# A change to a kernel

A Trainium2 kernel in raw Bass. Each change is traced through the code before it is run; then its result is given, and at the end why.

## The inputs

From the reference program:

~~~python
kernel_name = 'mk_lm_tower_d1_tok_ids1024_r4_07c82b'
~~~

The reference program's inputs, by name, type and shape:

~~~text
x: int32 [2, 1024]
L0_tok_W: float32 [50257, 256]
L0_attn_wqkv: float32 [256, 3072]
L0_attn_wo: float32 [1024, 256]
L0_ffn_router_w: float32 [8, 256]
L0_ffn_gate_w: float32 [8, 704, 256]
L0_ffn_up_w: float32 [8, 704, 256]
L0_ffn_down_w: float32 [8, 256, 704]
~~~

## The kernel

This version passes the check below. Parts that the changes do not touch are left out, as marked.

~~~python
from contextlib import ExitStack
import numpy as np
import concourse.bass as bass
from concourse import mybir
ALU = mybir.AluOpType
ACT = mybir.ActivationFunctionType
AX = mybir.AxisListType
F32 = mybir.dt.float32
F16 = mybir.dt.float16
BF16 = mybir.dt.bfloat16
I32 = mybir.dt.int32
U32 = mybir.dt.uint32
P = 128
B, S, DM = 2, 1024, 256
H, D = 16, 64
E, FF, TOPK = 8, 704, 2
T = B * S
NT = T // P
BT = S // P
KC = DM // P
NP_ = H // 2
NU = B * NP_
FC = -(-FF // P)
FH = FF // 2
SLOT_TILES = TOPK * T // P + E - 1
EPS = 1e-5
W_SCALE = 64.0
M_SCALE = 64.0
NEG = -1.0e10
PIECES = []
# ... lines 31 to 36 left out
PCOLS = _col
NPC = len(PIECES)
SLOTS = 2 * NPC
RING = 4
MPIECES = [(qt, hh, hf, min(512, (qt + 1) * P - 512 * hf))
           for qt in range(BT) for hh in range(2) for hf in range(1 if qt < 4 else 2)]
NMP = len(MPIECES)
MAX_AT = {5: (0, 1), 7: (2, 3), 9: (4, 5), 11: (6, 7)}
MAX_AT.update({13 + i: (8 + 2 * i, 9 + 2 * i) for i in range(8)})
MAX_ROWS_AT = 22
VALUES_AT = {9: (0, (0, 1, 2, 3)), 15: (0, (4,)), 16: (0, (5,)), 17: (0, (6,)), 18: (0, (7,)),
             20: (1, (0, 1, 2, 3)), 23: (1, (4,))}
CONTEXT_AT = {0: 0, 2: 1}
OUTPUT_AT = {1: 0, 2: 1, 3: 2, 4: 3}
Q_AT = [0, 5 * D]
K_AT = [2 * D, 7 * D]
HALVES = 10 * D
TP_USES = BT + 1 + 2
SIDE_USES = NMP + BT // 2
def project_at(s):
    return s // 2 if s % 2 == 0 and 0 <= s // 2 < BT else None
def pack_at(s):
    return (s - 3) // 2 if s % 2 == 1 and 0 <= (s - 3) // 2 < BT else None
def first(n):
    return isinstance(n, int) and n == 0
def before_pack(n, t):
    return t if first(n) else TP_USES * n - 2 + t
def before_maxima(n):
    return before_pack(n, BT)
def before_context(n, g):
    return (TP_USES * n + 2 * (BT + 1) if not (isinstance(n, int) and n == NU - 1) else TP_USES * n + BT + 1) + g
def before_max(n, i):
    return i if first(n) else SIDE_USES * n - BT // 2 + i
def before_output(n, j):
    return (SIDE_USES * n + NMP + (NMP if not (isinstance(n, int) and n == NU - 1) else 0)) + j
def program(nc, ids, emb, wqkv, wo, router, gate, up, down, rope_c, rope_s, out):
    xs = nc.dram_tensor("slot_x", (SLOT_TILES * P, DM), F32).ap()
    ys = nc.dram_tensor("slot_y", (SLOT_TILES * P, DM), F32).ap()
    top = ExitStack()
    with top:
        def sbt(ctx, name, shape, dt):
            return ctx.enter_context(nc.sbuf_tensor(name, shape, dt))
        def sem(ctx, name):
            return ctx.enter_context(nc.semaphore(name))
# ... lines 81 to 87 left out
        banks = [top.enter_context(nc.psum_tensor(f"bank{i}", [P, 512], F32)) for i in range(8)]
# ... lines 89 to 92 left out
def layernorm_stats(nc, dve, act_ready, act_done, stat_done, h, norm):
    stats, mv, veps, std, rstd = norm
    for t in range(NT):
        nc.vector.bn_stats(stats[:, t % 2, :], h[:, t, :]).then_inc(stat_done, 1)
        dve.wait_ge(stat_done, 2 * t + 1)
        nc.vector.bn_aggr(mv[:, t, :], stats[:, t % 2, :]).then_inc(stat_done, 1)
    dve.wait_ge(stat_done, 2 * NT)
    nc.vector.tensor_scalar(veps[:], mv[:, :, 1], EPS, None, ALU.add).then_inc(act_ready, 1)
    dve.wait_ge(act_done, 1)
    nc.vector.reciprocal(rstd[:], std[:]).then_inc(stat_done, 1)
    dve.wait_ge(stat_done, 2 * NT + 1)
def attention(nc, sbt, sem, h, ident, norm, banks, ids, emb, wqkv, wo, rope_c, rope_s, xs):
    stats, mv, veps, std, rstd = norm
    ctx = ExitStack()
    with ctx:
        def sb(name, shape, dt):
            return sbt(ctx, name, shape, dt)
        def sm(name):
            return sem(ctx, name)
# ... lines 112 to 120 left out
        xT = sb("xT", [P, 2, KC, T], F16)
# ... lines 122 to 142 left out
        w32 = probs[:, :, :].rearrange("p a c -> p (a c)")[:, 0:KC * NP_ * 384]
# ... lines 144 to 164 left out
        max_ready, y_ready, side_free = sm("max_ready"), sm("y_ready"), sm("side_free")
# ... lines 166 to 170 left out
        def _(sp):
            sp.dma_start(ids_sb[:], ids).then_inc(s_ids, 16)
            sp.dma_start(w32, wqkv).then_inc(s_wqkv, 16)
            sp.dma_start(rc[:, :, :, :].rearrange("p t a d -> p (t a d)"), rope_c).then_inc(s_rope_tab, 16)
            sp.dma_start(rs[:, :, :, :].rearrange("p t a d -> p (t a d)"), rope_s).then_inc(s_rope_tab, 16)
            sp.dma_start(wo_sb[:, :, :].rearrange("p u n -> p (u n)"), wo).then_inc(s_wo, 16)
            sp.wait_ge(s_zero, 1)
            sp.dma_start(xs.rearrange("(p r) d -> p r d", r=SLOT_TILES),
                         zeros[:, :].unsqueeze(1).to_broadcast([P, SLOT_TILES, DM])).then_inc(s_fill, 16)
            def max_row(n, b):
                sp.wait_ge(tp_free, before_maxima(n) + 1)
                for hh in range(2):
                    sp.dma_start(aug[64:65, b, hh, :],
                                 mT[8 * hh:8 * hh + 8, :]).then_inc(mrow_ready, 16)
            max_row(0, 0)
            with sp.Fori(0, NP_ - 1) as p:
                max_row(2 * p + 1, 1)
                max_row(2 * p + 2, 0)
            max_row(NU - 1, 1)
            sp.wait_ge(s_fill, 16)
        @block.gpsimd
        def _(pool):
            nc.gpsimd.memset(zeros[:], 0.0).then_inc(s_zero, 1)
            pool.wait_ge(s_ids, 16)
            for t in range(NT):
                nc.gpsimd.indirect_dma_start(
                    out=h[:, t, :], out_offset=None, in_=emb,
                    in_offset=bass.IndirectOffsetOnAxis(ap=ids_sb[:, t:t + 1], axis=0)).then_inc(s_emb, 16)
            nc.gpsimd.memset(ident[:], 0.0).then_inc(s_c, 1)
            nc.gpsimd.memset(maskf[:], 0.0).then_inc(s_c, 1)
            pool.wait_ge(s_c, 2)
            nc.gpsimd.affine_select(out=ident[:], in_=ident[:], compare_op=ALU.not_equal, fill=1.0, base=0,
                                    pattern=[[-1, P]], channel_multiplier=1).then_inc(s_c, 1)
            nc.gpsimd.affine_select(out=maskf[:, 0, :], in_=maskf[:, 0, :], compare_op=ALU.is_ge, fill=NEG, base=0,
                                    pattern=[[-1, P]], channel_multiplier=1).then_inc(s_c, 1)
            nc.gpsimd.affine_select(out=maskf[:, 1, :], in_=maskf[:, 1, :], compare_op=ALU.is_ge, fill=NEG, base=0,
                                    pattern=[[1, P]], channel_multiplier=-1).then_inc(s_c, 1)
            pool.wait_ge(s_c, 5)
            nc.gpsimd.tensor_copy(ident16[:], ident[:]).then_inc(s_const, 1)
            nc.gpsimd.tensor_copy(identb[:], ident[:]).then_inc(s_const, 1)
            nc.gpsimd.tensor_copy(mask_q[:], maskf[:, 0, :]).then_inc(s_const, 1)
            nc.gpsimd.tensor_copy(mask_k[:], maskf[:, 1, :]).then_inc(s_const, 1)
            pool.sem_inc(s_xlo, 4)
            with pool.Fori(0, NT // 4) as g:
                for j in range(4):
                    pool.wait_ge(s_xhi, 4 * g + j + 1)
                    nc.gpsimd.tensor_tensor(x16[:, j, 1, :], xn[:, j, :], x16[:, j, 0, :],
                                            ALU.subtract).then_inc(s_xlo, 1)
            def low_halves(n, s):
                kt, q, w, c = PIECES[s % NPC]
                pool.wait_ge(st_free, 2 + SLOTS * n + s + 1)
                nc.gpsimd.tensor_tensor(p16[1][:, s // NPC, c:c + w], p32[:, s % RING, 0:w],
                                        p16[0][:, s // NPC, c:c + w], ALU.subtract).then_inc(plo_done, 1)
            pool.sem_inc(plo_done, RING)
            with pool.Fori(0, NU) as n:
                for s in range(SLOTS):
                    low_halves(n, s)
# ... lines 228 to 243 left out
            def value_high(n, b, t):
                act.wait_ge(rope_terms, 2 * (BT * n + t) + 2)
                nc.scalar.activation(v[:, 0, b, t, :, 0:D],
                                     qkv_ps[t % 2][:, 256:384].rearrange("p (h d) -> p h d", h=2),
                                     ACT.Copy).then_inc(vhi_ready, 1)
            def keys_twice(n, t):
                act.wait_ge(hi_ready, BT * n + t + 1)
                k = halves[:, t % 2].rearrange("p (a c) -> p a c", a=2)
                nc.scalar.activation(k[:, :, K_AT[0] + D:K_AT[0] + 2 * D], k[:, :, K_AT[0]:K_AT[0] + D],
                                     ACT.Copy).then_inc(twice_ready, 1)
            def stacks(n, b, t):
                act.wait_ge(pack_tp, BT * n + t + 1)
                nc.scalar.activation(stack[:, b, :, t * P:(t + 1) * P],
                                     tp16[:, 0:512].rearrange("p (a t) -> p a t", a=4), ACT.Copy)
                nc.scalar.activation(aug[0:64, b, :, t * P:(t + 1) * P],
                                     tp16[0:64, 256:768].rearrange("p (a t) -> p a t", a=4),
                                     ACT.Copy).then_inc(tp_free, 1)
            def exps(n, s):
                kt, q, w, c = PIECES[s % NPC]
                act.wait_ge(st_ready, SLOTS * n + s + 1)
                act.wait_ge(plo_done, SLOTS * n + s + 1)
                nc.scalar.activation(p32[:, s % RING, 0:w], st_ps[s % 2][:, 0:w], ACT.Exp)
                nc.scalar.activation(p16[0][:, s // NPC, c:c + w], st_ps[s % 2][:, 0:w],
                                     ACT.Exp).then_inc(st_free, 1)
            def maxima(n):
                act.wait_ge(max_tp, n + 1)
                nc.scalar.activation(mT[:], tp16[0:16, 0:P], ACT.Copy).then_inc(tp_free, 1)
            def context(n, g):
                act.wait_ge(ctx_tp, 2 * n + g + 1)
                nc.scalar.activation(cT[:, g, :], tp_ps[:, :], ACT.Copy).then_inc(tp_free, 1)
# ... lines 274 to 315 left out
            def project(n, p, b, t):
                i = BT * n + t
                if not (isinstance(i, int) and i < 2):
                    pe.wait_ge(qkv_free, i - 1)
                tok = S * b + P * t
                for kc in range(KC):
                    for a, c in ((0, 0), (0, 1), (1, 0)):
                        mm = nc.tensor.matmul(qkv_ps[t % 2][:, 0:384], xT[:, a, kc, tok:tok + P],
                                              w16[:, c, kc, bass.ds(p, 1), :].rearrange("p o c -> p (o c)"),
                                              start=(kc == 0 and a == 0 and c == 0), stop=(kc == KC - 1 and a == 1))
                mm.then_inc(qkv_ready, 1)
# ... lines 327 to 353 left out
            def max_rows(n):
                pe.wait_ge(m16_ready, n + 1)
                pe.wait_ge(tp_free, before_maxima(n))
                nc.tensor.transpose(tp16[0:16, 0:P], m16[:], ident16[:]).then_inc(max_tp, 1)
            def scores(n, b, s):
                kt, q, w, c = PIECES[s % NPC]
                hh = s // NPC
                pe.wait_ge(st_free, SLOTS * n + s + 1)
                ps = st_ps[s % 2]
                nc.tensor.matmul(ps[:, 0:w], stack[:, b, hh, kt * P:(kt + 1) * P], stack[:, b, 2 + hh, q:q + w],
                                 start=True, stop=False)
                mm = nc.tensor.matmul(ps[:, 0:w], aug[0:65, b, 2 + hh, kt * P:(kt + 1) * P],
                                      aug[0:65, b, hh, q:q + w], start=False, stop=(q != kt * P))
                if q == kt * P:
                    mm = nc.tensor.matmul(ps[:, 0:P], identb[:], mask_k[:], start=False, stop=True)
                mm.then_inc(st_ready, 1)
# ... lines 370 to 385 left out
            def context(n, g):
                pe.wait_ge(ctx_free, 1 + 4 * n + 3 + g)
                pe.wait_ge(tp_free, before_context(n, g))
                for i in range(4):
                    mm = nc.tensor.transpose(tp_ps[:, i * P:(i + 1) * P],
                                             cx[:, 4 * g + i].rearrange("p h d -> p (h d)"), ident[:])
                mm.then_inc(ctx_tp, 1)
            def output(n, p, j):
                if j % 2 == 0:
                    pe.wait_ge(tp_free, before_context(n, j // 2) + 1)
                pe.wait_ge(side_free, before_output(n, j) - 1)
                for i in range(2):
                    t = 2 * j + i
                    mm = nc.tensor.matmul(side_ps[j % 2][:, i * DM:(i + 1) * DM],
                                          cT[:, t // 4, (t % 4) * P:(t % 4 + 1) * P],
                                          wo_sb[:, bass.ds(p, 1), :].rearrange("p o c -> p (o c)"),
                                          start=True, stop=True)
                mm.then_inc(y_ready, 1)
# ... lines 404 to 447 left out
        def _(dve):
# ... lines 449 to 455 left out
            with dve.Fori(0, NT // 4) as g:
                for j in range(4):
                    t = 4 * g + j
                    dve.wait_ge(s_xlo, t + 1)
                    nc.vector.tensor_scalar(xn[:, j, :], h[:, bass.ds(t, 1), :].rearrange("p o c -> p (o c)"),
                                            mv[:, bass.ds(t, 1), 0], rstd[:, bass.ds(t, 1)],
                                            ALU.subtract, ALU.mult).then_inc(s_xn, 1)
            dve.wait_ge(s_whi, 1)
            nc.vector.scalar_tensor_tensor(w16lo, w32, W_SCALE, w16hi, ALU.mult, ALU.subtract).then_inc(s_wlo, 1)
            dve.wait_ge(s_rope_tab, 32)
            def rope_products(n, t):
                i = t % 2
                ps = qkv_ps[i]
                dve.wait_ge(qkv_ready, BT * n + t + 1)
                qk = ps[:, 0:256].rearrange("p (a d) -> p a d", a=4)
                nc.vector.tensor_tensor(rope_a[:, i], qk, rc[:, t], ALU.mult).then_inc(rope_terms, 1)
                swapped = bass.AP(ps, D // 2, [[512, P], [D, 4], [-(D // 2), 2], [1, D // 2]])
                nc.vector.tensor_tensor(rope_b[:, i].rearrange("p a (s d) -> p a s d", s=2), swapped,
                                        rs[:, t].rearrange("p a (s d) -> p a s d", s=2),
                                        ALU.mult).then_inc(rope_terms, 1)
            def rope_sum(n, t):
                i = t % 2
                dve.wait_ge(rope_terms, 2 * (BT * n + t) + 2)
                nc.vector.tensor_tensor(roped[:, i], rope_a[:, i], rope_b[:, i], ALU.add).then_inc(roped_ready, 1)
            def places(t, low):
                return bass.AP(halves, HALVES * (t % 2) + D * low,
                               [[2 * HALVES, P], [K_AT[0] + D * low, 2], [5 * D, 2], [1, D]])
            def rotated(t):
                return roped[:, t % 2].rearrange("p (a h) d -> p a h d", a=2)
            def high(n, t):
                g = BT * n + t
                dve.wait_ge(roped_ready, g + 1)
                if not (isinstance(g, int) and g < 2):
                    dve.wait_ge(pack_tp, g - 1)
                nc.vector.tensor_copy(places(t, 0), rotated(t)).then_inc(hi_ready, 1)
            def low(n, t):
                dve.wait_ge(hi_ready, BT * n + t + 1)
                nc.vector.tensor_tensor(places(t, 1), rotated(t), places(t, 0), ALU.subtract).then_inc(lo_ready, 1)
            def value_low(n, b, t):
                dve.wait_ge(vhi_ready, BT * n + t + 1)
                nc.vector.tensor_tensor(v[:, 1, b, t, :, 0:D],
                                        qkv_ps[t % 2][:, 256:384].rearrange("p (h d) -> p h d", h=2),
                                        v[:, 0, b, t, :, 0:D], ALU.subtract).then_inc(qkv_free, 1)
            def maximum(n, i):
                qt, hh, hf, w = MPIECES[i]
                dve.wait_ge(max_ready, NMP * n + i + 1)
                nc.vector.reduce_max(mx[:, hf, 8 * hh + qt:8 * hh + qt + 1], side_ps[i % 2][:, 0:w],
                                     AX.X).then_inc(side_free, 1)
            def negate(n):
                dve.wait_ge(side_free, before_max(n, NMP))
                nc.vector.tensor_scalar(mneg[:], mx[:], -1.0 / M_SCALE, None, ALU.mult).then_inc(mneg_ready, 1)
                dve.wait_ge(mneg_ready, n + 1)
                nc.vector.tensor_tensor(m16[:], mneg[:, 0, :], mneg[:, 1, :], ALU.min).then_inc(m16_ready, 1)
            def normalize(n, hh, g):
                i = 4 * n + 2 * hh + g
                acc = ctx_ps[:, 0:260].rearrange("p (q d) -> p q d", q=4)
                dve.wait_ge(pv_ready, i + 1)
                nc.vector.reciprocal(rsum[:], acc[:, :, D]).then_inc(rsum_ready, 1)
                dve.wait_ge(rsum_ready, i + 1)
                nc.vector.tensor_tensor(cx[:, 4 * g:4 * g + 4, hh, :], acc[:, :, 0:D],
                                        rsum[:, :].unsqueeze(2).to_broadcast([P, 4, D]),
                                        ALU.mult).then_inc(ctx_free, 1)
            def residual(n, b, j):
                dve.wait_ge(y_ready, 4 * n + j + 1)
                rows = h[:, BT * b + 2 * j:BT * b + 2 * j + 2, :]
                nc.vector.tensor_tensor(rows, side_ps[j % 2][:, :].rearrange("p (t c) -> p t c", t=2), rows,
                                        ALU.add).then_inc(side_free, 1)
# ... lines 523 to 567 left out
def experts(nc, sbt, sem, h, ident, norm, banks, router, gate, up, down, xs, ys, out):
    stats, mv, veps, std, rstd = norm
    ctx = ExitStack()
    with ctx:
        pos = sbt(ctx, "pos", [P, TOPK, NT], I32)
        gates = sbt(ctx, "gates", [P, NT, 8], F32)
        tile_expert = sbt(ctx, "tile_expert", [1, SLOT_TILES], I32)
        gate_sb = sbt(ctx, "gate_sb", [P, E, KC, FF], F32)
        up_sb = sbt(ctx, "up_sb", [P, E, KC, FF], F32)
        down_sb = sbt(ctx, "down_sb", [P, E, FC, DM], F32)
        weights_in = sem(ctx, "weights_in")
        tail_zero = sem(ctx, "tail_zero")
        with ExitStack() as c:
            route(nc, c, sbt, sem, h, ident, norm, banks, router, gate, up, down, xs,
                  pos, gates, tile_expert, gate_sb, up_sb, down_sb, weights_in, tail_zero)
        with ExitStack() as c:
            feed_forward(nc, c, sbt, sem, ident, banks, xs, ys, tile_expert, gate_sb, up_sb, down_sb,
                         weights_in, tail_zero)
        with ExitStack() as c:
            combine(nc, c, sbt, sem, h, ys, pos, gates, out)
def route(nc, ctx, sbt, sem, h, ident, norm, banks, router, gate, up, down, xs,
          pos, gates, tile_expert, gate_sb, up_sb, down_sb, weights_in, tail_zero):
    stats, mv, veps, std, rstd = norm
    def sb(name, shape, dt):
        return sbt(ctx, name, shape, dt)
    def sm(name):
        return sem(ctx, name)
    xn = sb("xn2", [P, NT, DM], F32)
    xT = sb("xT2", [P, 2, KC, P], F32)
# ... lines 597 to 608 left out
    before = sb("before", [P, P], F32)
# ... lines 610 to 616 left out
    tiles = sb("tiles", [P, E], F32)
# ... lines 618 to 620 left out
    posf = sb("posf", [P, TOPK, NT], F32)
    past = sb("past", [1, SLOT_TILES, E], F32)
    texp = sb("texp", [1, SLOT_TILES], F32)
    c_made, c_sel = sm("c_made"), sm("c_sel")
    r_in = sm("r_in")
    stat, var, root = sm("stat"), sm("var"), sm("root")
    xn_ready, xtp, xt_ready, lg_ready = sm("xn_ready2"), sm("xtp2"), sm("xt_ready2"), sm("lg_ready2")
    sh_ready, ex_ready = sm("sh_ready"), sm("ex_ready")
    chosen_ready, ranks_ready, step_done, pos_ready = sm("chosen_ready"), sm("ranks_ready"), sm("step_done"), sm("pos_ready")
    scattered = sm("scattered")
    block = ctx.enter_context(nc.Block())
    @block.sync
    def _(sp):
        sp.dma_start(router_sb[:, :, :].rearrange("p k e -> p (k e)"), router).then_inc(r_in, 16)
        for e in range(E):
            sp.dma_start(gate_sb[:, e].rearrange("p k f -> p (k f)"), gate[e]).then_inc(weights_in, 16)
            sp.dma_start(up_sb[:, e].rearrange("p k f -> p (k f)"), up[e]).then_inc(weights_in, 16)
            sp.dma_start(down_sb[:, e, 0:FF // P, :],
                         down[e, 0:FF // P * P, :].rearrange("(c p) d -> p c d", p=P)).then_inc(weights_in, 16)
            sp.dma_start(down_sb[0:FF % P, e, FC - 1, :], down[e, FF // P * P:FF, :]).then_inc(weights_in, 16)
    @block.gpsimd
    def _(pool):
        nc.gpsimd.memset(down_sb[FF % P:P, :, FC - 1, :], 0.0).then_inc(tail_zero, 1)
        pool.wait_ge(tail_zero, 1)
        nc.gpsimd.iota(iota_e[:], pattern=[[1, E]], base=0, channel_multiplier=0,
                       allow_small_or_imprecise_dtypes=True).then_inc(c_made, 1)
        nc.gpsimd.iota(iota_t[:], pattern=[[1, SLOT_TILES]], base=0, channel_multiplier=0,
                       allow_small_or_imprecise_dtypes=True).then_inc(c_made, 1)
        nc.gpsimd.memset(ones[:], 1.0).then_inc(c_sel, 1)
        pool.wait_ge(c_sel, 1)
        nc.gpsimd.affine_select(out=before[:], in_=ones[:], compare_op=ALU.is_gt, fill=0.0, base=0,
                                pattern=[[1, P]], channel_multiplier=-1).then_inc(c_made, 1)
        pool.wait_ge(pos_ready, 1)
        for k in range(TOPK):
            for t in range(NT):
                nc.gpsimd.indirect_dma_start(
                    out=xs, out_offset=bass.IndirectOffsetOnAxis(ap=pos[:, k, t:t + 1], axis=0),
                    in_=xn[:, t, :], in_offset=None).then_inc(scattered, 16)
        pool.wait_ge(scattered, 16 * TOPK * NT)
    @block.scalar
    def _(act):
        act.wait_ge(var, 1)
        nc.scalar.activation(std[:], veps[:], ACT.Sqrt).then_inc(root, 1)
        for t in range(NT):
            act.wait_ge(xtp, t + 1)
            nc.scalar.activation(xT[:, t % 2].rearrange("p k t -> p (k t)"), banks[t % 2][:, 0:KC * P],
                                 ACT.Copy).then_inc(xt_ready, 1)
        act.wait_ge(sh_ready, 1)
        nc.scalar.activation(expd[:], shifted[:], ACT.Exp).then_inc(ex_ready, 1)
    @block.tensor
    def _(pe):
        pe.wait_ge(r_in, 16)
        def logit(t):
            pe.wait_ge(xt_ready, t + 1)
            for kc in range(KC):
                mm = nc.tensor.matmul(banks[2][:, t * E:(t + 1) * E], xT[:, t % 2, kc, :], router_sb[:, kc, :],
                                      start=(kc == 0), stop=(kc == KC - 1))
            mm.then_inc(lg_ready, 1)
        for t in range(NT):
            pe.wait_ge(xn_ready, t + 1)
            if t >= 2:
                pe.wait_ge(xt_ready, t - 1)
            for kc in range(KC):
                mm = nc.tensor.transpose(banks[t % 2][:, kc * P:(kc + 1) * P], xn[:, t, kc * P:(kc + 1) * P], ident[:])
            mm.then_inc(xtp, 1)
            if t >= 1:
                logit(t - 1)
        logit(NT - 1)
        pe.wait_ge(chosen_ready, 1)
        pe.wait_ge(c_made, 3)
        flat = chosen[:, :, :].rearrange("p t e -> p (t e)")
        nc.tensor.matmul(banks[3][:, 0:NT * E], before[:], flat, start=True, stop=True)
        nc.tensor.matmul(banks[4][:, 0:NT * E], ones[:], flat, start=True, stop=True).then_inc(ranks_ready, 1)
    @block.vector
    def _(dve):
        done = [0]
        def step(ins):
            done[0] += 1
            ins.then_inc(step_done, 1)
            dve.wait_ge(step_done, done[0])
        layernorm_stats(nc, dve, var, root, stat, h, norm)
        for t in range(NT):
            nc.vector.tensor_scalar(xn[:, t, :], h[:, t, :], mv[:, t, 0:1], rstd[:, t:t + 1],
                                    ALU.subtract, ALU.mult).then_inc(xn_ready, 1)
        dve.wait_ge(lg_ready, NT)
        step(nc.vector.tensor_copy(logits[:, :, :].rearrange("p t e -> p (t e)"), banks[2][:, 0:NT * E]))
        step(nc.vector.reduce_max(rmax[:], logits[:], AX.X))
        nc.vector.tensor_tensor(shifted[:], logits[:], rmax[:, :].unsqueeze(2).to_broadcast([P, NT, E]),
                                ALU.subtract).then_inc(sh_ready, 1)
        dve.wait_ge(ex_ready, 1)
        step(nc.vector.reduce_sum(total[:], expd[:], AX.X))
# ... lines 712 to 751 left out
        step(nc.vector.reduce_sum(posf[:], picked[:], AX.X))
        nc.vector.tensor_copy(pos[:], posf[:]).then_inc(pos_ready, 1)
        step(nc.vector.tensor_tensor(past[:], iota_t[:, :].unsqueeze(2).to_broadcast([1, SLOT_TILES, E]),
                                     ecum[0:1, ea].unsqueeze(1).to_broadcast([1, SLOT_TILES, E]), ALU.is_ge))
        step(nc.vector.reduce_sum(texp[:], past[:], AX.X))
        step(nc.vector.tensor_scalar(tile_expert[:], texp[:], float(E - 1), None, ALU.min))
def feed_forward(nc, ctx, sbt, sem, ident, banks, xs, ys, tile_expert, gate_sb, up_sb, down_sb,
                 weights_in, tail_zero):
    def sb(name, shape, dt):
        return sbt(ctx, name, shape, dt)
    def sm(name):
        return sem(ctx, name)
    x_in = sb("x_in", [P, 2, DM], F32)
    xT = sb("xT3", [P, 2, KC, P], F32)
    sg = sb("sg", [P, FF], F32)
    hh = sb("hh", [P, FC * P], F32)
    hT = sb("hT", [P, FC, P], F32)
    y_sb = sb("y_sb", [P, 2, DM], F32)
    x_loaded = [sm("x_loaded0"), sm("x_loaded1")]
    y_stored = [sm("y_stored0"), sm("y_stored1")]
    pad_zero, xt_tp, xt_ready = sm("pad_zero"), sm("xt_tp"), sm("xt_ready")
    g_ready, u_ready, sg_ready, hh_ready = sm("g_ready"), sm("u_ready"), sm("sg_ready"), sm("hh_ready")
    ht_tp, ht_ready, y_ready, y_free = sm("ht_tp"), sm("ht_ready"), sm("y_ready3"), sm("y_free3")
    xt_ps = banks[0]
    y_ps = banks[1]
    ht_ps = banks[2:4]
    g_ps = banks[4:6]
    u_ps = banks[6:8]
    n_loops = (SLOT_TILES - 1) // 2
    assert SLOT_TILES == 2 * n_loops + 1
    block = ctx.enter_context(nc.Block())
    @block.sync
    def _(sp):
        def load(j, b):
            sp.dma_start(x_in[:, b, :], xs[bass.ds(j * P, P), :]).then_inc(x_loaded[b], 16)
        def store(j, b):
            sp.wait_ge(y_free, j + 2)
            sp.dma_start(ys[bass.ds(j * P, P), :], y_sb[:, b, :]).then_inc(y_stored[b], 16)
        sp.sem_inc(y_stored[0], 16)
        sp.sem_inc(y_stored[1], 16)
        load(0, 0)
        load(1, 1)
        with sp.Fori(0, n_loops - 1) as i:
            for b in range(2):
                j = 2 * i + b
                sp.wait_ge(xt_tp, j + 1)
                load(j + 2, b)
                store(j, b)
        sp.wait_ge(xt_tp, SLOT_TILES - 2)
        load(SLOT_TILES - 1, 0)
        for j in range(SLOT_TILES - 3, SLOT_TILES):
            store(j, j % 2)
        sp.wait_ge(y_stored[0], 16 + 16 * (n_loops + 1))
        sp.wait_ge(y_stored[1], 16 + 16 * n_loops)
    @block.scalar
    def _(act):
        def silu(j):
            act.wait_ge(g_ready, j + 1)
            for c in range(2):
                last = nc.scalar.activation(sg[:, c * FH:(c + 1) * FH], g_ps[c][:, 0:FH], ACT.Silu)
            last.then_inc(sg_ready, 1)
        def hidden_copy(j):
            act.wait_ge(ht_tp, j + 1)
            nc.scalar.activation(hT[:, 0:4, :].rearrange("p c t -> p (c t)"), ht_ps[0][:, :], ACT.Copy)
            nc.scalar.activation(hT[:, 4:FC, :].rearrange("p c t -> p (c t)"), ht_ps[1][:, 0:(FC - 4) * P],
                                 ACT.Copy).then_inc(ht_ready, 1)
        silu(0)
        with act.Fori(0, n_loops) as i:
            for b in range(2):
                j = 2 * i + 1 + b
                hidden_copy(j - 1)
                silu(j)
        hidden_copy(SLOT_TILES - 1)
    @block.vector
    def _(dve):
        def x_copy(j, b):
            dve.wait_ge(xt_tp, j + 1)
            nc.vector.tensor_copy(xT[:, b].rearrange("p k t -> p (k t)"), xt_ps[:, 0:KC * P]).then_inc(xt_ready, 1)
        def gated(j):
            dve.wait_ge(sg_ready, j + 1)
            dve.wait_ge(u_ready, j + 1)
            for c in range(2):
                last = nc.vector.tensor_tensor(hh[:, c * FH:(c + 1) * FH], u_ps[c][:, 0:FH],
                                               sg[:, c * FH:(c + 1) * FH], ALU.mult)
            last.then_inc(hh_ready, 1)
        def y_copy(j, b):
            dve.wait_ge(y_ready, j + 1)
            dve.wait_ge(y_stored[b], 16 * (j // 2 + 1) if isinstance(j, int) else 16 * y_index[0] + 16)
            nc.vector.tensor_copy(y_sb[:, b, :], y_ps[:, 0:DM]).then_inc(y_free, 1)
        y_index = [0]
        nc.vector.memset(hh[:, FF:FC * P], 0.0).then_inc(pad_zero, 1)
        dve.sem_inc(y_free, 1)
        x_copy(0, 0)
        gated(0)
        with dve.Fori(0, n_loops) as i:
            y_index[0] = i
            for b in range(2):
                j = 2 * i + 1 + b
                x_copy(j, 1 - b)
                gated(j)
                y_copy(j - 1, b)
        y_copy(SLOT_TILES - 1, 0)
    @block.tensor
    def _(pe):
        pe.wait_ge(weights_in, 16 * 4 * E)
        pe.wait_ge(tail_zero, 1)
        pe.wait_ge(pad_zero, 1)
        def x_transpose(j, b, i):
            pe.wait_ge(x_loaded[b], 16 * (i + 1))
            if not isinstance(j, int):
                pe.wait_ge(xt_ready, j)
            for kc in range(KC):
                mm = nc.tensor.transpose(xt_ps[:, kc * P:(kc + 1) * P], x_in[:, b, kc * P:(kc + 1) * P], ident[:])
            mm.then_inc(xt_tp, 1)
        def gate_up(j, b):
            e = nc.tensor.value_load(tile_expert[0:1, bass.ds(j, 1)], min_val=0, max_val=E - 1)
            pe.wait_ge(xt_ready, j + 1)
            for w, ps, ready in ((gate_sb, g_ps, g_ready), (up_sb, u_ps, u_ready)):
                for c in range(2):
                    for kc in range(KC):
                        mm = nc.tensor.matmul(ps[c][:, 0:FH], xT[:, b, kc, :],
                                              w[:, bass.ds(e, 1), kc, c * FH:(c + 1) * FH].rearrange("p o f -> p (o f)"),
                                              start=(kc == 0), stop=(kc == KC - 1))
                mm.then_inc(ready, 1)
            return e
        def hidden_transpose(j):
            pe.wait_ge(hh_ready, j + 1)
            for c in range(FC):
                mm = nc.tensor.transpose(ht_ps[c // 4][:, (c % 4) * P:(c % 4 + 1) * P], hh[:, c * P:(c + 1) * P], ident[:])
            mm.then_inc(ht_tp, 1)
        def down_proj(j):
            e = nc.tensor.value_load(tile_expert[0:1, bass.ds(j, 1)], min_val=0, max_val=E - 1)
            pe.wait_ge(ht_ready, j + 1)
            pe.wait_ge(y_free, j + 1)
            for c in range(FC):
                mm = nc.tensor.matmul(y_ps[:, 0:DM], hT[:, c, :],
                                      down_sb[:, bass.ds(e, 1), c, :].rearrange("p o d -> p (o d)"),
                                      start=(c == 0), stop=(c == FC - 1))
            mm.then_inc(y_ready, 1)
        x_transpose(0, 0, 0)
        gate_up(0, 0)
        with pe.Fori(0, n_loops) as i:
            for b in range(2):
                j = 2 * i + 1 + b
                x_transpose(j, 1 - b, i + b)
                hidden_transpose(j - 1)
                gate_up(j, 1 - b)
                down_proj(j - 1)
        hidden_transpose(SLOT_TILES - 1)
        down_proj(SLOT_TILES - 1)
def combine(nc, ctx, sbt, sem, h, ys, pos, gates, out):
    RING = 4
    y = sbt(ctx, "y_pair", [P, RING, TOPK, DM], F32)
    y_in = [sem(ctx, f"y_in{r}") for r in range(RING)]
    added, first, stored = sem(ctx, "added"), sem(ctx, "first"), sem(ctx, "stored")
    block = ctx.enter_context(nc.Block())
    @block.gpsimd
    def _(pool):
        for t in range(NT):
            if t >= RING:
                pool.wait_ge(added, t - RING + 1)
            for k in range(TOPK):
                nc.gpsimd.indirect_dma_start(
                    out=y[:, t % RING, k, :], out_offset=None, in_=ys,
                    in_offset=bass.IndirectOffsetOnAxis(ap=pos[:, k, t:t + 1], axis=0)).then_inc(y_in[t % RING], 16)
    @block.vector
    def _(dve):
        for t in range(NT):
            dve.wait_ge(y_in[t % RING], 32 * (t // RING + 1))
            nc.vector.scalar_tensor_tensor(h[:, t, :], y[:, t % RING, 0, :], gates[:, t, 0:1], h[:, t, :],
                                           ALU.mult, ALU.add).then_inc(first, 1)
            dve.wait_ge(first, t + 1)
            nc.vector.scalar_tensor_tensor(h[:, t, :], y[:, t % RING, 1, :], gates[:, t, 1:2], h[:, t, :],
                                           ALU.mult, ALU.add).then_inc(added, 1)
    @block.sync
    def _(sp):
        for t in range(NT):
            sp.wait_ge(added, t + 1)
            sp.dma_start(out[t * P:(t + 1) * P, :], h[:, t, :]).then_inc(stored, 16)
        sp.wait_ge(stored, 16 * NT)
def rope_tables():
    half = D // 2
    fraction = (np.float32(2.0) * np.arange(half, dtype=np.float32) / np.float32(D)).astype(np.float32)
    timescale = (np.float32(10000.0) ** fraction).astype(np.float32)
    angle = (np.arange(S, dtype=np.float32)[:, None] / timescale).astype(np.float32)
    sin, cos = np.sin(angle), np.cos(angle)
    scale = np.array([D ** -0.5, D ** -0.5, 1.0, 1.0], np.float32) / np.float32(W_SCALE)
    def lay(a):
        a = (a[:, None, :] * scale[None, :, None]).astype(np.float32)
        return np.ascontiguousarray(a.reshape(BT, P, 4, D).transpose(1, 0, 2, 3)).reshape(P, BT * 4 * D)
    return lay(np.concatenate([cos, cos], 1)), lay(np.concatenate([-sin, sin], 1))
def kernel(x, L0_tok_W, L0_attn_wqkv, L0_attn_wo, L0_ffn_router_w, L0_ffn_gate_w, L0_ffn_up_w, L0_ffn_down_w):
# ... lines 944 to 947 left out
    def up_layout(w):
        return np.asarray(w).transpose(0, 2, 1).reshape(E, KC, P, FF).transpose(0, 2, 1, 3).reshape(E, P, KC * FF)
# ... lines 950 to 963 left out
    args = [nc.dram_tensor(name, a.shape, mybir.dt.from_np(a.dtype), kind="ExternalInput").ap()
            for name, a in arrays.items()]
    out = nc.dram_tensor("out", (T, DM), F32, kind="ExternalOutput").ap()
# ... lines 967 to 970 left out
~~~

## The check

Each version is built for the chip and then run in the instruction-level simulator with its race detector on. The run must end, and the outputs must be finite and agree with the reference within bounds. A version can fail by a data race, a semaphore race, a deadlock, NaN or inf, wrong values, a read of memory that it has not written, or a refusal by the build. The simulator fills memory that was never written with NaN and refuses most reads of bytes that still belong to an earlier tile.

## Change 1, to the kernel above

~~~diff
--- before.py
+++ after.py
@@ -572,21 +572,35 @@
         pos = sbt(ctx, "pos", [P, TOPK, NT], I32)
         gates = sbt(ctx, "gates", [P, NT, 8], F32)
         tile_expert = sbt(ctx, "tile_expert", [1, SLOT_TILES], I32)
-        gate_sb = sbt(ctx, "gate_sb", [P, E, KC, FF], F32)
-        up_sb = sbt(ctx, "up_sb", [P, E, KC, FF], F32)
-        down_sb = sbt(ctx, "down_sb", [P, E, FC, DM], F32)
-        weights_in = sem(ctx, "weights_in")
+        gate_sb = sbt(ctx, "gate_sb", [P, 2, E, KC, FF], F16)
+        up_sb = sbt(ctx, "up_sb", [P, 2, E, KC, FF], F16)
+        down_sb = sbt(ctx, "down_sb", [P, 2, E, FC, DM], F16)
+        split_lo = sem(ctx, "split_lo")
         tail_zero = sem(ctx, "tail_zero")
         with ExitStack() as c:
             route(nc, c, sbt, sem, h, ident, norm, banks, router, gate, up, down, xs,
-                  pos, gates, tile_expert, gate_sb, up_sb, down_sb, weights_in, tail_zero)
+                  pos, gates, tile_expert, gate_sb, up_sb, down_sb, split_lo, tail_zero)
         with ExitStack() as c:
             feed_forward(nc, c, sbt, sem, ident, banks, xs, ys, tile_expert, gate_sb, up_sb, down_sb,
-                         weights_in, tail_zero)
+                         split_lo, tail_zero)
         with ExitStack() as c:
             combine(nc, c, sbt, sem, h, ys, pos, gates, out)
+STAGES = 3
+EARLY = 8
+MATRICES = 3 * E
+def loads_before(m):
+    return sum(16 * (2 if k % 3 == 2 else 1) for k in range(m % STAGES, m + 1, STAGES))
+def matrix_parts(m, w_in, gate_sb, up_sb, down_sb):
+    e, kind = m // 3, m % 3
+    staged = w_in[:, m % STAGES, :]
+    if kind < 2:
+        w = (gate_sb, up_sb)[kind]
+        return [(staged[:, 0:KC * FF], *(w[:, a, e].rearrange("p k f -> p (k f)") for a in range(2)))]
+    full = FF // P
+    return [(staged[:, 0:full * DM], *(down_sb[:, a, e, 0:full].rearrange("p c d -> p (c d)") for a in range(2))),
+            (staged[0:FF % P, full * DM:], *(down_sb[0:FF % P, a, e, full] for a in range(2)))]
 def route(nc, ctx, sbt, sem, h, ident, norm, banks, router, gate, up, down, xs,
-          pos, gates, tile_expert, gate_sb, up_sb, down_sb, weights_in, tail_zero):
+          pos, gates, tile_expert, gate_sb, up_sb, down_sb, split_lo, tail_zero):
     stats, mv, veps, std, rstd = norm
     def sb(name, shape, dt):
         return sbt(ctx, name, shape, dt)
@@ -621,8 +635,11 @@
     posf = sb("posf", [P, TOPK, NT], F32)
     past = sb("past", [1, SLOT_TILES, E], F32)
     texp = sb("texp", [1, SLOT_TILES], F32)
+    w_in = sb("w_in", [P, STAGES, FC * DM], F32)
     c_made, c_sel = sm("c_made"), sm("c_sel")
     r_in = sm("r_in")
+    w_loaded = [sm(f"w_loaded{r}") for r in range(STAGES)]
+    split_hi = sm("split_hi")
     stat, var, root = sm("stat"), sm("var"), sm("root")
     xn_ready, xtp, xt_ready, lg_ready = sm("xn_ready2"), sm("xtp2"), sm("xt_ready2"), sm("lg_ready2")
     sh_ready, ex_ready = sm("sh_ready"), sm("ex_ready")
@@ -632,15 +649,20 @@
     @block.sync
     def _(sp):
         sp.dma_start(router_sb[:, :, :].rearrange("p k e -> p (k e)"), router).then_inc(r_in, 16)
-        for e in range(E):
-            sp.dma_start(gate_sb[:, e].rearrange("p k f -> p (k f)"), gate[e]).then_inc(weights_in, 16)
-            sp.dma_start(up_sb[:, e].rearrange("p k f -> p (k f)"), up[e]).then_inc(weights_in, 16)
-            sp.dma_start(down_sb[:, e, 0:FF // P, :],
-                         down[e, 0:FF // P * P, :].rearrange("(c p) d -> p c d", p=P)).then_inc(weights_in, 16)
-            sp.dma_start(down_sb[0:FF % P, e, FC - 1, :], down[e, FF // P * P:FF, :]).then_inc(weights_in, 16)
+        for m in range(MATRICES):
+            if m >= STAGES:
+                sp.wait_ge(split_lo, m - STAGES + 1)
+            e, r = m // 3, m % STAGES
+            if m % 3 < 2:
+                sp.dma_start(w_in[:, r, 0:KC * FF], (gate, up)[m % 3][e]).then_inc(w_loaded[r], 16)
+            else:
+                full = FF // P
+                sp.dma_start(w_in[:, r, 0:full * DM].rearrange("p (c d) -> p c d", c=full),
+                             down[e, 0:full * P, :].rearrange("(c p) d -> p c d", p=P)).then_inc(w_loaded[r], 16)
+                sp.dma_start(w_in[0:FF % P, r, full * DM:], down[e, full * P:FF, :]).then_inc(w_loaded[r], 16)
     @block.gpsimd
     def _(pool):
-        nc.gpsimd.memset(down_sb[FF % P:P, :, FC - 1, :], 0.0).then_inc(tail_zero, 1)
+        nc.gpsimd.memset(down_sb[FF % P:P, :, :, FC - 1, :], 0.0).then_inc(tail_zero, 1)
         pool.wait_ge(tail_zero, 1)
         nc.gpsimd.iota(iota_e[:], pattern=[[1, E]], base=0, channel_multiplier=0,
                        allow_small_or_imprecise_dtypes=True).then_inc(c_made, 1)
@@ -661,12 +683,23 @@
     def _(act):
         act.wait_ge(var, 1)
         nc.scalar.activation(std[:], veps[:], ACT.Sqrt).then_inc(root, 1)
+        def highs(m):
+            act.wait_ge(w_loaded[m % STAGES], loads_before(m))
+            for w32, hi, lo in matrix_parts(m, w_in, gate_sb, up_sb, down_sb):
+                last = nc.scalar.activation(hi, w32, ACT.Copy, scale=W_SCALE)
+            last.then_inc(split_hi, 1)
+        for m in range(STAGES):
+            highs(m)
         for t in range(NT):
+            if t >= NT - (EARLY - STAGES):
+                highs(t - NT + EARLY)
             act.wait_ge(xtp, t + 1)
             nc.scalar.activation(xT[:, t % 2].rearrange("p k t -> p (k t)"), banks[t % 2][:, 0:KC * P],
                                  ACT.Copy).then_inc(xt_ready, 1)
         act.wait_ge(sh_ready, 1)
         nc.scalar.activation(expd[:], shifted[:], ACT.Exp).then_inc(ex_ready, 1)
+        for m in range(EARLY, MATRICES):
+            highs(m)
     @block.tensor
     def _(pe):
         pe.wait_ge(r_in, 16)
@@ -702,6 +735,13 @@
         for t in range(NT):
             nc.vector.tensor_scalar(xn[:, t, :], h[:, t, :], mv[:, t, 0:1], rstd[:, t:t + 1],
                                     ALU.subtract, ALU.mult).then_inc(xn_ready, 1)
+        def lows(m):
+            dve.wait_ge(split_hi, m + 1)
+            for w32, hi, lo in matrix_parts(m, w_in, gate_sb, up_sb, down_sb):
+                last = nc.vector.scalar_tensor_tensor(lo, w32, W_SCALE, hi, ALU.mult, ALU.subtract)
+            last.then_inc(split_lo, 1)
+        for m in range(EARLY):
+            lows(m)
         dve.wait_ge(lg_ready, NT)
         step(nc.vector.tensor_copy(logits[:, :, :].rearrange("p t e -> p (t e)"), banks[2][:, 0:NT * E]))
         step(nc.vector.reduce_max(rmax[:], logits[:], AX.X))
@@ -755,30 +795,39 @@
                                      ecum[0:1, ea].unsqueeze(1).to_broadcast([1, SLOT_TILES, E]), ALU.is_ge))
         step(nc.vector.reduce_sum(texp[:], past[:], AX.X))
         step(nc.vector.tensor_scalar(tile_expert[:], texp[:], float(E - 1), None, ALU.min))
+        for m in range(EARLY, MATRICES):
+            lows(m)
 def feed_forward(nc, ctx, sbt, sem, ident, banks, xs, ys, tile_expert, gate_sb, up_sb, down_sb,
-                 weights_in, tail_zero):
+                 split_lo, tail_zero):
     def sb(name, shape, dt):
         return sbt(ctx, name, shape, dt)
     def sm(name):
         return sem(ctx, name)
     x_in = sb("x_in", [P, 2, DM], F32)
-    xT = sb("xT3", [P, 2, KC, P], F32)
+    xT = sb("xT3", [P, 2, 2, KC, P], F16)
     sg = sb("sg", [P, FF], F32)
     hh = sb("hh", [P, FC * P], F32)
-    hT = sb("hT", [P, FC, P], F32)
+    hT = sb("hT", [P, 2, FC * P], F16)
     y_sb = sb("y_sb", [P, 2, DM], F32)
     x_loaded = [sm("x_loaded0"), sm("x_loaded1")]
     y_stored = [sm("y_stored0"), sm("y_stored1")]
-    pad_zero, xt_tp, xt_ready = sm("pad_zero"), sm("xt_tp"), sm("xt_ready")
+    pad_zero, xt_tp, x_hi, x_lo = sm("pad_zero"), sm("xt_tp"), sm("x_hi"), sm("x_lo")
     g_ready, u_ready, sg_ready, hh_ready = sm("g_ready"), sm("u_ready"), sm("sg_ready"), sm("hh_ready")
-    ht_tp, ht_ready, y_ready, y_free = sm("ht_tp"), sm("ht_ready"), sm("y_ready3"), sm("y_free3")
+    ht_tp, ht_hi, ht_lo, y_ready, y_free = sm("ht_tp"), sm("ht_hi"), sm("ht_lo"), sm("y_ready3"), sm("y_free3")
     xt_ps = banks[0]
     y_ps = banks[1]
     ht_ps = banks[2:4]
     g_ps = banks[4:6]
     u_ps = banks[6:8]
-    n_loops = (SLOT_TILES - 1) // 2
-    assert SLOT_TILES == 2 * n_loops + 1
+    LAST = SLOT_TILES - 1
+    assert LAST % 2 == 0
+    ht_cols = [(0, 4 * P), (4 * P, FC * P)]
+    def tiles(engine, step):
+        with engine.Fori(0, LAST // 2 - 1) as i:
+            for b in range(2):
+                step(2 * i + 1 + b, 1 - b, True)
+        step(LAST - 1, 1, True)
+        step(LAST, 0, False)
     block = ctx.enter_context(nc.Block())
     @block.sync
     def _(sp):
@@ -791,89 +840,106 @@
         sp.sem_inc(y_stored[1], 16)
         load(0, 0)
         load(1, 1)
-        with sp.Fori(0, n_loops - 1) as i:
+        with sp.Fori(0, LAST // 2 - 1) as i:
             for b in range(2):
                 j = 2 * i + b
                 sp.wait_ge(xt_tp, j + 1)
                 load(j + 2, b)
                 store(j, b)
-        sp.wait_ge(xt_tp, SLOT_TILES - 2)
-        load(SLOT_TILES - 1, 0)
-        for j in range(SLOT_TILES - 3, SLOT_TILES):
+        sp.wait_ge(xt_tp, LAST - 1)
+        load(LAST, 0)
+        for j in range(LAST - 2, LAST + 1):
             store(j, j % 2)
-        sp.wait_ge(y_stored[0], 16 + 16 * (n_loops + 1))
-        sp.wait_ge(y_stored[1], 16 + 16 * n_loops)
+        sp.wait_ge(y_stored[0], 16 + 16 * (LAST // 2 + 1))
+        sp.wait_ge(y_stored[1], 16 + 16 * (LAST // 2))
     @block.scalar
     def _(act):
+        def x_high(j, b):
+            act.wait_ge(xt_tp, j + 1)
+            nc.scalar.activation(xT[:, b, 0].rearrange("p k t -> p (k t)"), xt_ps[:, 0:KC * P],
+                                 ACT.Copy).then_inc(x_hi, 1)
         def silu(j):
             act.wait_ge(g_ready, j + 1)
             for c in range(2):
-                last = nc.scalar.activation(sg[:, c * FH:(c + 1) * FH], g_ps[c][:, 0:FH], ACT.Silu)
+                last = nc.scalar.activation(sg[:, c * FH:(c + 1) * FH], g_ps[c][:, 0:FH], ACT.Silu,
+                                            scale=1.0 / W_SCALE)
             last.then_inc(sg_ready, 1)
-        def hidden_copy(j):
+        def hidden_high(j):
             act.wait_ge(ht_tp, j + 1)
-            nc.scalar.activation(hT[:, 0:4, :].rearrange("p c t -> p (c t)"), ht_ps[0][:, :], ACT.Copy)
-            nc.scalar.activation(hT[:, 4:FC, :].rearrange("p c t -> p (c t)"), ht_ps[1][:, 0:(FC - 4) * P],
-                                 ACT.Copy).then_inc(ht_ready, 1)
+            for c, (lo, hi) in enumerate(ht_cols):
+                nc.scalar.activation(hT[:, 0, lo:hi], ht_ps[c][:, 0:hi - lo], ACT.Copy).then_inc(ht_hi, 1)
+        def step(j, b, more):
+            hidden_high(j - 1)
+            if more:
+                x_high(j + 1, 1 - b)
+            silu(j)
+        x_high(0, 0)
+        x_high(1, 1)
         silu(0)
-        with act.Fori(0, n_loops) as i:
-            for b in range(2):
-                j = 2 * i + 1 + b
-                hidden_copy(j - 1)
-                silu(j)
-        hidden_copy(SLOT_TILES - 1)
+        tiles(act, step)
+        hidden_high(LAST)
     @block.vector
     def _(dve):
-        def x_copy(j, b):
-            dve.wait_ge(xt_tp, j + 1)
-            nc.vector.tensor_copy(xT[:, b].rearrange("p k t -> p (k t)"), xt_ps[:, 0:KC * P]).then_inc(xt_ready, 1)
+        def x_low(j, b):
+            dve.wait_ge(x_hi, j + 1)
+            nc.vector.tensor_tensor(xT[:, b, 1].rearrange("p k t -> p (k t)"), xt_ps[:, 0:KC * P],
+                                    xT[:, b, 0].rearrange("p k t -> p (k t)"), ALU.subtract).then_inc(x_lo, 1)
         def gated(j):
             dve.wait_ge(sg_ready, j + 1)
             dve.wait_ge(u_ready, j + 1)
             for c in range(2):
-                last = nc.vector.tensor_tensor(hh[:, c * FH:(c + 1) * FH], u_ps[c][:, 0:FH],
-                                               sg[:, c * FH:(c + 1) * FH], ALU.mult)
+                last = nc.vector.scalar_tensor_tensor(hh[:, c * FH:(c + 1) * FH], u_ps[c][:, 0:FH], 1.0 / W_SCALE,
+                                                      sg[:, c * FH:(c + 1) * FH], ALU.mult, ALU.mult)
             last.then_inc(hh_ready, 1)
-        def y_copy(j, b):
+        def hidden_low(j):
+            for c, (lo, hi) in enumerate(ht_cols):
+                dve.wait_ge(ht_hi, 2 * j + c + 1)
+                last = nc.vector.tensor_tensor(hT[:, 1, lo:hi], ht_ps[c][:, 0:hi - lo], hT[:, 0, lo:hi], ALU.subtract)
+            last.then_inc(ht_lo, 1)
+        def y_copy(j, b, stored):
             dve.wait_ge(y_ready, j + 1)
-            dve.wait_ge(y_stored[b], 16 * (j // 2 + 1) if isinstance(j, int) else 16 * y_index[0] + 16)
-            nc.vector.tensor_copy(y_sb[:, b, :], y_ps[:, 0:DM]).then_inc(y_free, 1)
-        y_index = [0]
+            dve.wait_ge(y_stored[b], 16 * stored)
+            nc.vector.tensor_scalar(y_sb[:, b, :], y_ps[:, 0:DM], 1.0 / W_SCALE, None, ALU.mult).then_inc(y_free, 1)
+        def step(j, b, stored, more):
+            hidden_low(j - 1)
+            if more:
+                x_low(j + 1, 1 - b)
+            gated(j)
+            y_copy(j - 1, 1 - b, stored)
         nc.vector.memset(hh[:, FF:FC * P], 0.0).then_inc(pad_zero, 1)
         dve.sem_inc(y_free, 1)
-        x_copy(0, 0)
+        x_low(0, 0)
+        x_low(1, 1)
         gated(0)
-        with dve.Fori(0, n_loops) as i:
-            y_index[0] = i
+        with dve.Fori(0, LAST // 2 - 1) as i:
             for b in range(2):
-                j = 2 * i + 1 + b
-                x_copy(j, 1 - b)
-                gated(j)
-                y_copy(j - 1, b)
-        y_copy(SLOT_TILES - 1, 0)
+                step(2 * i + 1 + b, 1 - b, i + 1, True)
+        step(LAST - 1, 1, LAST // 2, True)
+        step(LAST, 0, LAST // 2, False)
+        y_copy(LAST, 0, LAST // 2 + 1)
     @block.tensor
     def _(pe):
-        pe.wait_ge(weights_in, 16 * 4 * E)
+        pe.wait_ge(split_lo, MATRICES)
         pe.wait_ge(tail_zero, 1)
         pe.wait_ge(pad_zero, 1)
-        def x_transpose(j, b, i):
-            pe.wait_ge(x_loaded[b], 16 * (i + 1))
-            if not isinstance(j, int):
-                pe.wait_ge(xt_ready, j)
+        def x_transpose(j, b, loads):
+            pe.wait_ge(x_loaded[b], 16 * loads)
+            if not (isinstance(j, int) and j == 0):
+                pe.wait_ge(x_lo, j)
             for kc in range(KC):
                 mm = nc.tensor.transpose(xt_ps[:, kc * P:(kc + 1) * P], x_in[:, b, kc * P:(kc + 1) * P], ident[:])
             mm.then_inc(xt_tp, 1)
         def gate_up(j, b):
             e = nc.tensor.value_load(tile_expert[0:1, bass.ds(j, 1)], min_val=0, max_val=E - 1)
-            pe.wait_ge(xt_ready, j + 1)
+            pe.wait_ge(x_lo, j + 1)
             for w, ps, ready in ((gate_sb, g_ps, g_ready), (up_sb, u_ps, u_ready)):
-                for c in range(2):
-                    for kc in range(KC):
-                        mm = nc.tensor.matmul(ps[c][:, 0:FH], xT[:, b, kc, :],
-                                              w[:, bass.ds(e, 1), kc, c * FH:(c + 1) * FH].rearrange("p o f -> p (o f)"),
-                                              start=(kc == 0), stop=(kc == KC - 1))
+                for kc in range(KC):
+                    for a, d in ((0, 0), (0, 1), (1, 0)):
+                        for c in range(2):
+                            mm = nc.tensor.matmul(ps[c][:, 0:FH], xT[:, b, a, kc, :],
+                                                  w[:, d, bass.ds(e, 1), kc, c * FH:(c + 1) * FH].rearrange("p o f -> p (o f)"),
+                                                  start=(kc == 0 and a == 0 and d == 0), stop=(kc == KC - 1 and a == 1))
                 mm.then_inc(ready, 1)
-            return e
         def hidden_transpose(j):
             pe.wait_ge(hh_ready, j + 1)
             for c in range(FC):
@@ -881,24 +947,30 @@
             mm.then_inc(ht_tp, 1)
         def down_proj(j):
             e = nc.tensor.value_load(tile_expert[0:1, bass.ds(j, 1)], min_val=0, max_val=E - 1)
-            pe.wait_ge(ht_ready, j + 1)
+            pe.wait_ge(ht_lo, j + 1)
             pe.wait_ge(y_free, j + 1)
             for c in range(FC):
-                mm = nc.tensor.matmul(y_ps[:, 0:DM], hT[:, c, :],
-                                      down_sb[:, bass.ds(e, 1), c, :].rearrange("p o d -> p (o d)"),
-                                      start=(c == 0), stop=(c == FC - 1))
+                for a, d in ((0, 0), (0, 1), (1, 0)):
+                    mm = nc.tensor.matmul(y_ps[:, 0:DM], hT[:, a, c * P:(c + 1) * P],
+                                          down_sb[:, d, bass.ds(e, 1), c, :].rearrange("p o d -> p (o d)"),
+                                          start=(c == 0 and a == 0 and d == 0), stop=(c == FC - 1 and a == 1))
             mm.then_inc(y_ready, 1)
-        x_transpose(0, 0, 0)
+        def step(j, b, loads, more):
+            hidden_transpose(j - 1)
+            if more:
+                x_transpose(j + 1, 1 - b, loads)
+            gate_up(j, b)
+            down_proj(j - 1)
+        x_transpose(0, 0, 1)
+        x_transpose(1, 1, 1)
         gate_up(0, 0)
-        with pe.Fori(0, n_loops) as i:
+        with pe.Fori(0, LAST // 2 - 1) as i:
             for b in range(2):
-                j = 2 * i + 1 + b
-                x_transpose(j, 1 - b, i + b)
-                hidden_transpose(j - 1)
-                gate_up(j, 1 - b)
-                down_proj(j - 1)
-        hidden_transpose(SLOT_TILES - 1)
-        down_proj(SLOT_TILES - 1)
+                step(2 * i + 1 + b, 1 - b, i + 2, True)
+        step(LAST - 1, 1, LAST // 2 + 1, True)
+        step(LAST, 0, 0, False)
+        hidden_transpose(LAST)
+        down_proj(LAST)
 def combine(nc, ctx, sbt, sem, h, ys, pos, gates, out):
     RING = 4
     y = sbt(ctx, "y_pair", [P, RING, TOPK, DM], F32)
~~~

### Trace

1. Hunks in order.
 - `experts`: `gate_sb`, `up_sb`, `down_sb` become F16 with a high/low axis of 2, and `weights_in` becomes `split_lo`.
 - New helpers `loads_before` and `matrix_parts`, with STAGES=3, EARLY=8, MATRICES=24.
 - `route`: new `w_in` [P,3,1536] F32, `w_loaded[0..2]` and `split_hi`. SP stages 24 matrices, ACT writes highs, DVE writes lows, and the memset gains an axis.
 - `feed_forward`: F16 `xT` and `hT` with two parts. `xt_ready` becomes `x_hi`/`x_lo`, and `ht_ready` becomes `ht_hi`/`ht_lo`. `n_loops` becomes `LAST`, x transposes run one tile ahead, and 1/64 scales are added.

2. Sizes: T=2048, NT=16, SLOT_TILES=32+7=39, LAST=38, FC=6, FH=352. The weights stay at 45056+45056+49152=139264 bytes per partition (half-width, two copies). `w_in` adds 3*1536*4=18432. With `h` 16384, `xn2` 16384 and `xT2` 2048, the named large tiles give 192512, against about 212992 usable by the Trainium skill's SBUF page. Several small route tiles lie in left-out lines, so the exact total cannot be formed. The visible [P,NT,E]-sized tiles are 512 bytes each, so nothing printed exceeds the remaining 20480.

3. Do the staged shapes agree? For gate/up, `w_in[:, r, 0:1408]` matches the [P, KC*FF] source. For down, full=5: columns 0:1280 on 128 partitions, then `staged[0:64, 1280:]`, which is [64,256] and equals `down_sb[0:64, a, e, 5]`. Partitions 64..127 of chunk 5 are zeroed by `down_sb[FF % P:P, :, :, FC - 1, :]` for both parts and all experts, and PE waits `tail_zero`. Every weight byte a matmul reads therefore has a writer.

4. Load counts. Slot 2 always holds down matrices, with two DMAs of 16. `loads_before(2)`=32 and `loads_before(5)`=64; for slot 0, m=0 gives 16 and m=21 gives 128. Could a later load fill an earlier wait? Load m waits `split_lo` >= m-2, so `lows(m-3)` is done, and that follows `highs(m-3)`. Only one matrix per slot is in flight, and its wait names the full count. The same chain protects `w_in` from being overwritten early. In a down matrix, two ACT writes share one increment on the last. The ScalarE and VectorE queues are FIFO per the PSUM page; what carries this is that the increment sits on the last instruction of one in-order engine, a form also found in `stacks` and the old `hidden_copy`.

5. Can route deadlock? ACT does Sqrt, highs 0..2, then from t=11 highs 3..7 ahead of copies 11..15, then Exp, then highs 8..23. DVE does all 16 `xn`, lows 0..7, then waits `lg_ready` 16. `highs(3)` needs load 3, which needs `split_lo` 1; `lows(0)` needs only `split_hi` 1 and `xn` finished, and `xn` never waits on an ACT copy. `highs(7)` needs `split_lo` 5, thus `lows(4)`, thus `highs(4)` at t=12, earlier on ACT. `lows(7)` needs `highs(7)` at t=15, which precedes waiting for `xtp` 16. The logits then follow. After Exp, `highs(8)` needs only `split_lo` 6. `highs(11)` blocks until `lows(8)` at DVE's end, but the printed ACT code holds nothing further that DVE's softmax or ranking awaits (lines 712 to 751 are left out). The order drains.

6. Feed-forward slots. Loop i=0..17 gives j=1..36 with b=1 for odd j; then 37 and 38. j=1: `x_transpose(2,0,2)` waits the second load of slot 0. j=2: `x_transpose(3,1,2)`. j=36 (i=17): `x_transpose(37,1,19)`, and tile 37 is the 19th of slot 1. j=37: `x_transpose(38,0,20)`, the 20th of slot 0. Loads agree: SP's loop loads 2..37, then 38.

7. Bank 0, one buffer with transposes ahead: does `x_transpose(j+1)` overwrite tile j too early? It waits `x_lo` j+1, and `x_low(j)` itself waited `x_hi` j+1, so both readers are done. ACT and DVE do not read bank 0 together for the same reason. `xT` slot reuse: `x_high(j+1)` waits `xt_tp` j+2, and that transpose follows `gate_up(j-1)` in PE order. The tensor engine page says matmuls start and complete in program order, so the old reads are over.

8. Gate/up banks 4 to 7: `gate_up(j)` follows `hidden_transpose(j-1)`, which waited `hh_ready` j, so `gated(j-1)` and the silu before it are finished. Each bank gets `start` once, at kc=0,a=0,d=0, and the final product is a=1 at kc=1. The two c values are separate banks, so one start does not clear the other's group. `gated(j)` rewrites `hh` only after `u_ready` j+1, behind the transposes of the old `hh`.

9. Banks 2 and 3: `hidden_transpose(j-1)` follows `down_proj(j-2)`, which waited `ht_lo` j-1. DVE reads bank 2 after `ht_hi` 2j+1 while ACT may read bank 3: distinct banks. `hT` rewriting waits `ht_tp`, whose transposes follow the previous down projection. No overlap remains there.

10. y buffers: `y_copy(0,0)` waits 16*1, the initial increment. j=3 gives `y_copy(2,0)` at 32, after store 0. j=37: tile 36 needs 19, being 18 stores plus the seed. j=38: tile 37 needs 19, also 18 stores plus the seed. Tile 38 needs 20. SP ends at 336 and 320 for 20 and 19 stores. `down_proj(j-1)` waits `y_free` j, meaning copies through j-2 plus the seed, so bank 1 is free.

11. Is there a cycle in the new look-ahead? In step j, PE needs `gated(j-1)` and `x_low(j)`, both in DVE step j-1. ACT's `x_high(j+1)` needs PE's transpose, which precedes `gate_up(j)`. DVE's `x_low(j+1)` needs that high; `gated(j)` then needs silu(j), and `y_copy(j-1)` needs `down_proj(j-1)`, which needs `hidden_low(j-1)`, DVE's first act. Load j+1 is issued before SP's store(j-1). Every edge points backward.

12. Arithmetic and legality. Gate is 64 times too large and silu has scale 1/64; u is divided in `gated`; y is divided in `y_copy`. Dropping low*low leaves an error near 2^-22. Each DVE operation has at most one PSUM tensor. The operands of PE's matmuls in `gate_up` and `down_proj` are F16 on both sides. The pad columns of `hh` are zeroed, so the F16 tail holds no NaN. Ten `value_load` calls replace six; the Trainium skill does not say how many registers remain.

13. Weighing: no fault was found on any schedule. The riskiest new access is the early overwrite of the single `xt_ps` bank, closed by `pe.wait_ge(x_lo, j)` in `x_transpose`. What remains is unseen SBUF use and register use. The forecast is that the version will pass.

Verdict before the run: it passes the check (chance of passing: 86 in 100).

### Result

The version deadlocked.

~~~text
DeadlockException: Deadlock detected!
simulate(): machine quiescent with 5 timeline(s) still parked — deadlock:
  The program has branches, so an instruction said to be still to come may never run.
  Core 0: PE is stuck at I-6928 (EventSemaphore, just before kernel.py:954): ht_lo (Sem181) is 38 and must be >= 39. Everything found on this core that adds to it has run; DVE I-5923 (TensorTensor, kernel.py:897) is the last in program order.
  Core 0: DVE is stuck at I-5932 (EventSemaphore, just before kernel.py:902): y_ready3 (Sem182) is 38 and must be >= 39. PE I-7018 (Matmult, kernel.py:954) would add 1, but comes 30 instructions after I-6928, where PE is stuck.
  Core 0: SP is stuck at I-5774 (DMACopy, kernel.py:838): y_free3 (Sem183) is 39 and must be >= 40. DVE I-5933 (TensorScalarPtr, kernel.py:902) would add 1, but comes 1 instruction after I-5932, where DVE is stuck.
  Core 0: PL is stuck at I-7032 (EventSemaphore): barrier_Pool_Activation_PE_DVE_SP_gather (Sem96) is 1 and must be >= 4. PE I-7025 (Drain, just after kernel.py:954) would add 1, but comes 32 instructions after I-6928, where PE is stuck; 6 more instructions would add to it.
  Core 0: ACT is stuck at I-7024 (EventSemaphore, just after kernel.py:870): barrier_Pool_Activation_PE_DVE_SP_release (Sem97) is 0 and must be >= 1. PL I-7033 (EventSemaphore, just before kernel.py:986) would add 4, but comes 1 instruction after I-7032, where PL is stuck; 1 more instruction would add to it.
~~~

## Trying a fix

PE stands in the last `down_proj(LAST)`: `ht_lo` is 38 and must be >= 39, and everything that adds to it has run. The DVE `step(j, ...)` begins with `hidden_low(j - 1)`. The loop gives j = 1..36 and the two calls after it 37 and 38, so the low halves cover tiles 0..37, 38 increments. The change gave ACT a closing `hidden_high(LAST)` and PE a closing `hidden_transpose(LAST)` and `down_proj(LAST)`, but DVE closes with `y_copy(LAST, 0, LAST // 2 + 1)` alone. That copy needs `y_ready` 39, SP's last store needs `y_free` 40, and the barrier waits follow. A repair must write the low half of tile 38 in `hT[:, 1]`, not only raise the count, before that copy on DVE. The other printed tails of ACT, PE and SP are complete.

~~~diff
--- before.py
+++ after.py
@@ -917,4 +917,5 @@
         step(LAST - 1, 1, LAST // 2, True)
         step(LAST, 0, LAST // 2, False)
+        hidden_low(LAST)
         y_copy(LAST, 0, LAST // 2 + 1)
     @block.tensor
~~~

`hidden_low(LAST)` waits for `ht_hi` 77 and 78, which `hidden_high(LAST)` supplies, and raises `ht_lo` to 39. `down_proj(LAST)` then raises `y_ready` to 39. The final copy needs `y_stored[0]` at 320, the seed and 19 stores, and brings `y_free` to 40. No space is added. Banks 2 and 3 are not written again. The remaining risk is a value error that the deadlock hid, which weighs little. Chance of passing: 95 in 100.

The patched version passed the check.

The run confirms the cause: with `hidden_low(LAST)` in the DVE tail the version ends and its outputs agree with the reference; it was not run on a chip. The patch cures the fault, since it writes the missing low half and does not merely raise the count. It gives up no overlap and no part of the change. The code shows no other place to mend.

## Why change 1 failed

The wait in PE's last down projection is met only if the per-tile work that raises its semaphore runs once for each of the `SLOT_TILES` = 39 tiles. A step that handles tile j-1 leaves the last tile to the code after it. Before the change `hidden_copy` on ACT did this work alone, and `hidden_copy(SLOT_TILES - 1)` closed it.

On a chip (not run) the Trainium skill's page on debugging hangs lists unsatisfiable semaphore waits as a cause of kernel hangs.

The trace in hindsight. Step 11 went wrong. It tested the edges of a middle step j and concluded "Every edge points backward". PE's need in that step was traced to DVE step j-1, but the code after the last step was never matched the same way. Step 6 ran the loads to j=38, and step 10 accepted "Tile 38 needs 20" as one wait of the last y copy without asking whether `y_ready` would reach 39. Step 9 used `ht_lo` j-1 as a wait without counting its increments. Step 13 then called SBUF and register use all that remained, which was false: the gap stood in printed code, and the patched version passed with one line added there.

Counting `.then_inc(ht_lo, 1)` over j = 1 to 38 against the final wait of `LAST + 1` was possible before the run. The end waits of 336 and 320 in step 10 and the ten `value_load` calls in step 12 hold.

To carry over. When a loop step works on an earlier tile than its index, and the index goes no further than the last tile, some tiles are left to the code after the loop. Count each semaphore's increments through the epilogue of every engine that raises it against the last tile's wait. A stage for an earlier tile than the step's index that a change moves to or adds on another engine needs its own closing call there, if the index goes no further than the last tile.
